# A change to a kernel

A Trainium2 kernel in raw Bass. Each change is traced through the code before it is run; then its result is given, and at the end why.

## The inputs

From the reference program:

~~~python
kernel_name = 'mk_flamingo_gated_d1_seqx_r4_4e5f4d'
~~~

The reference program's inputs, by name, type and shape:

~~~text
x: float32 [8, 256, 512]
ctx_2048: float32 [8, 256, 512]
mask_BxS2_bk0: bool [8, 256]
g_xattn: float32 [1]
g_ffn: float32 [1]
L0_ffn_w_router: float32 [8, 512]
L0_ffn_w_gate: float32 [8, 192, 512]
L0_ffn_w_up: float32 [8, 192, 512]
L0_ffn_w_down: float32 [8, 512, 192]
~~~

## The kernel

This version passes the check below. Parts that the changes do not touch are left out, as marked.

~~~python
import concourse.bass as bass
from concourse import mybir
from concourse.alu_op_type import AluOpType as ALU
from contextlib import ExitStack
B, S, D = 8, 256, 512
T = B * S
E, I = 8, 192
NTK = 16
NT = 39
NTP = 40
KC = 4
DW = 520
ROWS = T + 128
NU = 5 * E
NST = 8
SPLIT = [0, 1, 1] + [2] * 15 + [1] * 4
NUA = NU - 4
HOLD = [3, 5, 7, 9]
NXT = 7
EPS = 1e-5
RB = 6
SCALE = float(D) ** -0.5
def flamingo(nc, x, ctxn, ctxt, mask, gates, wr, wgu, wd1, wd2, cst, cstb, out):
    fp32 = mybir.dt.float32
    f32r = mybir.dt.float32r
    bf16 = mybir.dt.bfloat16
    i32 = mybir.dt.int32
    u32 = mybir.dt.uint32
    ACT = mybir.ActivationFunctionType
    AX = mybir.AxisListType
    x2s = nc.dram_tensor("x2s", [ROWS, DW], fp32, kind="Internal").ap()
    ctx = ExitStack()
    with ctx:
        def sb(name, shape, dt=fp32, where=None):
            return (where or ctx).enter_context(nc.sbuf_tensor(name, shape, dt))
        def pb(name):
            return ctx.enter_context(nc.psum_tensor(name, [128, 512], fp32))
        def sem(name):
            return ctx.enter_context(nc.semaphore(name))
        WGh = sb("WGh", [128, E, KC, 2 * I], f32r)
        WGl = sb("WGl", [128, E, KC, 2 * I], f32r)
        WD1h = sb("WD1h", [128, E, D], f32r)
        WD1l = sb("WD1l", [128, E, D], f32r)
        WD2 = sb("WD2", [128, E, D], f32r)
        WGhf = WGh[:].rearrange("p e k c -> p (e k c)")
        WGlf = WGl[:].rearrange("p e k c -> p (e k c)")
        CS = sb("CS", [128, 446])
        ident = CS[:, 0:128]
        io128 = CS[:, 128:256]
        tv = CS[:, 256:272]
        io8 = CS[:, 272:304].rearrange("p (i k e) -> p i k e", i=2, k=2)
        lte = CS[:, 320:336].rearrange("p (a e) -> p a e", a=2)
        lq = CS[:, 336:337]
        eq = CS[:, 337:338]
        rcol = CS[:, 338:339]
        eps2 = CS[:, 340:341]
        mhalf = CS[:, 341:342]
        io40 = CS[:, 342:382]
        ones64 = CS[:, 382:446]
        CB = sb("CB", [128, 272], bf16)
        tri = CB[:, 0:128]
        onesb = CB[:, 128:256]
        idb = CB[0:B, 256:264]
        ebr = CB[0:1, 264:272]
        WR = sb("WR", [128, KC, E])
        rs1 = sb("rs1", [128, 16])
        rs2 = sb("rs2", [128, 16])
        nb1 = sb("nb1", [128, 16])
        nb2 = sb("nb2", [128, 16])
        mv1 = sb("mv1", [128, 16, 2])
        mv2 = sb("mv2", [128, 16, 2])
        st = sb("st", [128, 2, 6])
        nmx = sb("nmx", [128, 16])
        rsum = sb("rsum", [128, 16])
        rinv = sb("rinv", [128, 16])
        GB = sb("GB", [128, 10])
        comb = sb("comb", [128, 16, E])
        Rn = sb("Rn", [128, 9, E], bf16)
        Rt = sb("Rt", [128, E], bf16)
        MS = sb("MS", [128, 8, 2, E], bf16)
        IXI = sb("IXI", [128, NTP], i32)
        ER = sb("ER", [1, NTP], i32)
        a = ExitStack()
        X = sb("X", [128, NXT, D], where=a)
        CT = sb("CT", [128, 2, KC, S], where=a)
        CX = sb("CX", [128, 2, 2, D], where=a)
        XL = sb("XL", [128, D], where=a)
        XLT = sb("XLT", [128, 2, KC, 128], where=a)
        P = sb("P", [128, 2, S], where=a)
        PT = sb("PT", [128, 2, 2, 128], where=a)
        Y2 = sb("Y2", [128, 2, D], where=a)
        Y2T = sb("Y2T", [128, KC, 128], where=a)
        WS = sb("WS", [128, 2, 512], where=a)
        TA = sb("TA", [128, 4, 128], f32r, where=a)
        TB = sb("TB", [128, 4, 128], f32r, where=a)
        Z = Y2[:].rearrange("p i d -> p (i d)")[:, 0:DW]
        mrow = sb("mrow", [B, S], mybir.dt.uint8, where=a)
        mbf = P[0:B, 0, :]
# ... lines 99 to 109 left out
        OH = sb("OH", [128, 2, 2, E], where=a)
        pc = sb("pc", [128, 2, 2, E], where=a)
        pr = sb("pr", [128, 2, 2, E], where=a)
        sl = sb("sl", [128, 2, 2], where=a)
        Qi = sb("Qi", [128, 2, 2], i32, where=a)
        rr = sb("rr", [128, 2, 2], where=a)
        nti = sb("nti", [128, E], i32, where=a)
        ntf = sb("ntf", [128, E], where=a)
        pn = sb("pn", [128, 2, E], where=a)
        sv = sb("sv", [128, 2], where=a)
        bad = sb("bad", [128, 1], where=a)
        jq = sb("jq", [128, 1], where=a)
        sel = sb("sel", [128, NTP], where=a)
        selE = sb("selE", [128, NTP, E], bf16, where=a)
        eq8 = lte[:, 1, :]
        Tsb = sb("Tsb", [128, 128], where=a)
        zz = P[:, 0, 0:NTP]
        a.close()
        b_ = ExitStack()
        NX = 6
        XG = sb("XG", [128, NX, DW], where=b_)
        XTh = sb("XTh", [128, 2, KC, 128], f32r, where=b_)
        XTl = sb("XTl", [128, 2, KC, 128], f32r, where=b_)
        SG = sb("SG", [128, 2, I], where=b_)
        H = sb("H", [128, 2, 256], where=b_)
        HTh = sb("HTh", [128, 2, 2, 128], f32r, where=b_)
        HTl = sb("HTl", [128, 2, 2, 128], f32r, where=b_)
        YT = sb("YT", [128, 3, D], where=b_)
        EJ = sb("EJ", [128, NTP, E], where=b_)
        cj8 = sb("cj8", [128, 2, E], where=b_)
        cj = sb("cj", [128, 4], where=b_)
        b_.close()
        A0, A1, S0, S1, PO, PL, PC, PTB = [pb(n) for n in ("A0", "A1", "S0", "S1", "PO", "PL", "PC", "PTB")]
        SC = [S0, S1]
        def LG(b):
            return PL if b < B - 1 else A0
        s_c = sem("s_c")
        s_m = sem("s_m")
        s_cb2 = sem("s_cb2")
        s_x = [sem(f"s_xb{i}") for i in range(NXT)]
        s_ct = [sem(f"s_ct{i}") for i in range(2)]
        s_cx = [sem(f"s_cx{i}") for i in range(2)]
        s_ws = [sem(f"s_ws{i}") for i in range(NST)]
        s_z = sem("s_z")
        s_zd = sem("s_zd")
        s_d = sem("s_d")
        s_gt = sem("s_gt")
# ... lines 157 to 188 left out
        s_cb = sem("s_cb")
        s_oh = sem("s_oh")
        s_tab = sem("s_tab")
        s_wh = sem("s_wh")
        s_wl = sem("s_wl")
        s_so = [sem(f"s_so{i}") for i in range(4)]
        s_sy = [sem(f"s_sy{i}") for i in range(2)]
        s_scb = sem("s_scb")
        s_cnt = sem("s_cnt")
        s_tsb = sem("s_tsb")
        s_sel = sem("s_sel")
        s_ixp = sem("s_ixp")
        s_ixi = sem("s_ixi")
        s_erp = sem("s_erp")
        s_er = sem("s_er")
        s_ejp = sem("s_ejp")
        s_ej = sem("s_ej")
        s_g = [sem(f"s_g{i}") for i in range(NX)]
        s_tx = sem("s_tx")
        s_xh = sem("s_xh")
        s_xlo = sem("s_xlo")
        s_gu = sem("s_gu")
        s_sg = sem("s_sg")
        s_h = sem("s_h")
        s_th = sem("s_th")
        s_hh = sem("s_hh")
        s_hl = sem("s_hl")
        s_dn = sem("s_dn")
        s_cj = sem("s_cj")
        s_y = sem("s_y")
        s_add = sem("s_add")
        block = ctx.enter_context(nc.Block())
        def part(u):
            return u // 5, (u % 5 if u < NU - 5 else (u - 1) % 5)
        def wunit(u):
            e, n = part(u)
            if n < 3:
                c = slice(1536 * e + 512 * n, 1536 * e + 512 * n + 512)
                return wgu[3 * e + n], WGlf[:, c].bitcast(fp32), WGhf[:, c], WGlf[:, c]
            if n == 4:
                return wd2[e], WS[:, e % 2, :], WD2[:, e, :], WD2[64:128, e, :]
            return wd1[e], WD1l[:, e, :].bitcast(fp32), WD1h[:, e, :], WD1l[:, e, :]
        def units(s):
            return range(*[min(NUA, sum(SPLIT[:max(0, n)])) for n in (s, s + 1)])
        STEPS = NTK + 9
        @block.sync
        def _(sp):
            def loadx(k):
                if k >= NXT:
                    sp.wait_ge(s_so[(k - NXT) % 4], 16 * ((k - NXT) // 4 + 1))
                    sp.wait_ge(s_y2, k - NXT + 1)
                sp.dma_start(X[:, k % NXT, :], x[k // 2][:, k % 2, :]).then_inc(s_x[k % NXT], 16)
            def loadct(b):
                if b >= 2:
                    sp.wait_ge(s_sc, 2 * (b - 1))
                sp.dma_start(CT[:, b % 2, :, :], ctxt[b]).then_inc(s_ct[b % 2], 16)
            def loadcx(b):
                if b >= 2:
                    sp.wait_ge(s_pv, 2 * (b - 1))
                sp.dma_start(CX[:, b % 2, :, :], ctxn[b]).then_inc(s_cx[b % 2], 16)
            def rows(to, k):
                return to[k // 2 * S:(k // 2 + 1) * S, :].rearrange("(p i) d -> p i d", i=2)[:, k % 2, :]
            def loadw(u):
                if part(u)[1] == 4 and u >= 10:
                    sp.wait_ge(s_wl, 5 * part(u)[0] - 5)
                sp.dma_start(wunit(u)[1], wunit(u)[0]).then_inc(s_ws[u % NST], 16)
            loadx(0)
            sp.dma_start(CS[:, :], cst).then_inc(s_c, 16)
            sp.dma_start(mrow[:], mask).then_inc(s_m, 16)
            sp.dma_start(gr[:, :], gates).then_inc(s_m, 16)
            sp.dma_start(CB[:, :], cstb).then_inc(s_cb2, 16)
            loadx(1)
            loadct(0)
            loadcx(0)
            loadx(2)
            sp.dma_start(WR[:, :, :], wr).then_inc(s_cb2, 16)
            loadx(3)
            loadct(1)
            loadcx(1)
            for u in units(1):
                loadw(u)
            for k in range(4, NXT):
                loadx(k)
            sp.wait_ge(s_z, 1)
            sp.dma_start(x2s[T:ROWS, :], Z).then_inc(s_zd, 16)
            sp.dma_start(out[T:ROWS, :], Z[:, 0:D]).then_inc(s_zd, 16)
            for s in range(STEPS + 2):
                if s % 2 == 1 and 2 <= (s + 1) // 2 < B:
                    loadct((s + 1) // 2)
                if s % 2 == 0 and 2 <= s // 2 < B:
                    loadcx(s // 2)
                if NXT <= s + 3 < NTK:
                    loadx(s + 3)
                for u in units(s + 2):
                    loadw(u)
                if s == NTK + 3:
                    for u in range(NUA, NU):
                        loadw(u)
                k = s - 4
                if 0 <= k < NTK:
                    sp.wait_ge(s_y2, k + 1)
                    sp.dma_start(rows(x2s, k)[:, 0:D], Y2[:, k % 2, :]).then_inc(s_sy[k % 2], 16)
                k = s - 3
                if 0 <= k < NTK:
                    sp.wait_ge(s_x2, k + 1)
                    sp.dma_start(rows(out, k), X[:, k % NXT, :]).then_inc(s_so[k % 4], 16)
                if s >= 9 and s % 2 == 1 and (s - 9) // 2 < B:
                    b = (s - 9) // 2
                    sp.wait_ge(s_cb, b + 1)
                    sp.dma_start(x2s[b * S:(b + 1) * S, D:DW].rearrange("(p i) d -> p i d", i=2),
                                 comb[:, 2 * b:2 * b + 2, :]).then_inc(s_scb, 16)
        @block.gpsimd
        def _(pool):
            pool.memset(Z, 0.0).then_inc(s_z, 1)
            pool.wait_ge(s_c, 16)
            last = [None]
            def settle():
                if last[0]:
                    pool.wait_ge(*last[0])
            def rstd(mv, k, rs, s_in, s_out):
                last[0] = (s_out, k + 1)
                pool.wait_ge(s_in, k + 1)
                pool.tensor_tensor(out=rs[:, k:k + 1], in0=mv[:, k, 1:2], in1=mhalf, op=ALU.pow).then_inc(s_out, 1)
            def lo(u):
                pool.wait_ge(s_wh, u + 1)
                _, raw, hi, low = wunit(u)
                half = part(u)[1] == 4
                p = slice(64, 128) if half else slice(0, 128)
                if half:
                    settle()
                pool.tensor_tensor(out=low, in0=raw[p], in1=hi[p].bitcast(fp32), op=ALU.subtract).then_inc(s_wl, 1)
                last[0] = (s_wl, u + 1)
                if half:
                    settle()
            rstd(mv1, 0, rs1, s_st1, s_rs1)
            rstd(mv1, 1, rs1, s_st1, s_rs1)
            for s in range(STEPS):
                if s != NTK + 2:
                    for u in units(s - 1)[0:1]:
                        lo(u)
                if 0 <= s - 3 < NTK:
                    rstd(mv2, s - 3, rs2, s_st2, s_rs2)
                for u in units(s - 1)[0 if s == NTK + 2 else 1:]:
                    lo(u)
                if s + 2 < NTK:
                    rstd(mv1, s + 2, rs1, s_st1, s_rs1)
            pool.wait_ge(s_ixi, 1)
            pool.wait_ge(s_zd, 32)
            pool.wait_ge(s_sy[0], 16 * 8)
            pool.wait_ge(s_sy[1], 16 * 8)
            pool.wait_ge(s_scb, 16 * 8)
            for i in range(4):
                pool.wait_ge(s_so[i], 16 * 4)
            def gather(j):
                if j >= NX:
                    pool.wait_ge(s_tx, j - NX + 1)
                    pool.wait_ge(s_cj, j - NX + 1)
                pool.indirect_dma_start(out=XG[:, j % NX, :], out_offset=None, in_=x2s,
                                        in_offset=bass.IndirectOffsetOnAxis(ap=IXI[:, j:j + 1], axis=0))\
                    .then_inc(s_g[j % NX], 16)
            for j in range(NX):
                gather(j)
            for j in range(NT):
                pool.wait_ge(s_y, j + 1)
                if j:
                    pool.wait_ge(s_add, 16 * j)
                pool.indirect_dma_start(out=out, out_offset=bass.IndirectOffsetOnAxis(ap=IXI[:, j:j + 1], axis=0),
                                        in_=YT[:, j % 3, :], in_offset=None, compute_op=ALU.add)\
                    .then_inc(s_add, 16)
                if j + NX < NT:
                    gather(j + NX)
                if j in HOLD:
                    lo(NUA + HOLD.index(j))
            pool.wait_ge(s_add, 16 * NT)
        @block.scalar
        def _(act):
            act.wait_ge(s_m, 32)
            act.activation(gt[:, :], gr[:, :], ACT.Tanh).then_inc(s_gt, 1)
            def ev1(k):
                act.wait_ge(s_t1, k + 1)
                if k >= 2:
                    act.wait_ge(s_sc, k - 1)
                act.activation(XLT[:, k % 2, :, :], A0[:, :].rearrange("p (k c) -> p k c", k=KC), ACT.Copy)\
                    .then_inc(s_xt, 1)
            def exp(k):
                act.wait_ge(s_mx, k + 1)
                if k >= 2:
                    act.wait_ge(s_tp, k - 1)
                act.activation(P[:, k % 2, :], SC[k % 2][:, 0:S], ACT.Exp, bias=nmx[:, k:k + 1], scale=SCALE,
                               accum_out=rsum[:, k:k + 1]).then_inc(s_ex, 1)
            def evp(k):
                act.wait_ge(s_tp, k + 1)
                if k >= 2:
                    act.wait_ge(s_pv, k - 1)
                act.activation(PT[:, k % 2, :, :], SC[k % 2][:, 256:512].rearrange("p (k c) -> p k c", k=2),
                               ACT.Copy).then_inc(s_pt, 1)
            def ev2(k):
                act.wait_ge(s_t2, k + 1)
                if k >= 1:
                    act.wait_ge(s_rt, k)
                act.activation(Y2T[:, :, :], A1[:, :].rearrange("p (k c) -> p k c", k=KC), ACT.Copy)\
                    .then_inc(s_y2t, 1)
            def xln(k):
                act.wait_ge(s_nb1, k + 1)
                if k:
                    act.wait_ge(s_t1, k)
                act.activation(XL[:, :], X[:, k % NXT, :], ACT.Identity, bias=nb1[:, k:k + 1],
                               scale=rs1[:, k:k + 1]).then_inc(s_xl, 1)
            def x2ln(k):
                act.wait_ge(s_nb2, k + 1)
                if k == 0:
                    act.wait_ge(s_zd, 32)
                if k >= 2:
                    act.wait_ge(s_t2, k - 1)
                    act.wait_ge(s_sy[k % 2], 16 * (k // 2))
                act.activation(Y2[:, k % 2, :], X[:, k % NXT, :], ACT.Identity, bias=nb2[:, k:k + 1],
                               scale=rs2[:, k:k + 1]).then_inc(s_y2, 1)
            def hi(u):
                act.wait_ge(s_ws[u % NST], 16 * (u // NST + 1))
                act.activation(wunit(u)[2], wunit(u)[1], ACT.Copy).then_inc(s_wh, 1)
            xln(0)
            for s in range(STEPS):
                if 0 <= s - 4 < NTK:
                    ev2(s - 4)
                if s < NTK:
                    ev1(s)
                if s + 1 < NTK:
# ... lines 416 to 432 left out
            act.wait_ge(s_ixi, 1)
            act.activation(EJ[:, :, :], PL[:, 0:NTP * E].rearrange("p (j e) -> p j e", e=E), ACT.Copy,
                           scale=GB[:, 8:9])\
                .then_inc(s_ej, 1)
            def xhi(j):
                act.wait_ge(s_tx, j + 1)
                if j >= 2:
                    act.wait_ge(s_gu, j - 1)
                act.activation(XTh[:, j % 2, :, :], (A0, A1)[j % 2][:, :].rearrange("p (k c) -> p k c", k=KC),
                               ACT.Copy).then_inc(s_xh, 1)
            def silu(j):
                act.wait_ge(s_gu, j + 1)
                if j >= 2:
                    act.wait_ge(s_h, j - 1)
                act.activation(SG[:, j % 2, :], SC[j % 2][:, 0:I], ACT.Silu).then_inc(s_sg, 1)
            def hhi(j):
                act.wait_ge(s_th, j + 1)
                if j >= 2:
                    act.wait_ge(s_dn, j - 1)
                act.activation(HTh[:, j % 2, :, :], (PC, PTB)[j % 2][:, 0:256].rearrange("p (k c) -> p k c", k=2),
                               ACT.Copy).then_inc(s_hh, 1)
            def yev(j):
                act.wait_ge(s_dn, j + 1)
                act.wait_ge(s_cj, j + 1)
                if j >= 3:
                    act.wait_ge(s_add, 16 * (j - 2))
                act.activation(YT[:, j % 3, :], (PO, PL)[j % 2][:, :], ACT.Copy, scale=cj[:, j % 4:j % 4 + 1])\
                    .then_inc(s_y, 1)
            xhi(0)
            for j in range(NT + 1):
                if j < NT:
                    silu(j)
                if j + 1 < NT:
                    xhi(j + 1)
                if j >= 1:
                    yev(j - 1)
                if j < NT:
                    hhi(j)
                if j + 1 in HOLD:
                    hi(NUA + HOLD.index(j + 1))
        @block.vector
        def _(dve):
            chain = [0]
            def link(ins):
                chain[0] += 1
                ins.then_inc(s_d, 1)
                dve.wait_ge(s_d, chain[0])
            dve.memset(MS[:, :, :, :], 0.0).then_inc(s_ms0, 1)
            dve.memset(Rn[:, 0, :], 0.0).then_inc(s_rn, 1)
            link(dve.memset(gv[:, :], 0.0))
            def mark(ins):
                chain[0] += 1
                ins.then_inc(s_d, 1)
                return chain[0]
            def need(n):
                dve.wait_ge(s_d, n)
            def stats(src, mv, k, s_out):
                n = mark(dve.bn_stats(st[:, k % 2, :], src))
                yield
                need(n)
                n = mark(dve.bn_aggr(mv[:, k, :], st[:, k % 2, :]))
                yield
                need(n)
                dve.tensor_scalar(mv[:, k, 1:2], mv[:, k, 1:2], EPS, None, ALU.add).then_inc(s_out, 1)
                yield
            def st1(k):
                dve.wait_ge(s_x[k % NXT], 16 * (k // NXT + 1))
                yield from stats(X[:, k % NXT, :], mv1, k, s_st1)
            def nbias(mv, rs, nb, k, s_in, s_out):
                dve.wait_ge(s_in, k + 1)
                dve.tensor_scalar(nb[:, k:k + 1], mv[:, k, 0:1], rs[:, k:k + 1], -1.0, ALU.mult, ALU.mult)\
                    .then_inc(s_out, 1)
                yield
            def rowmax(k):
                dve.wait_ge(s_sc, k + 1)
                n = mark(dve.reduce_max(nmx[:, k:k + 1], SC[k % 2][:, 0:S], AX.X))
                yield
                need(n)
                dve.tensor_scalar(nmx[:, k:k + 1], nmx[:, k:k + 1], -SCALE, None, ALU.mult).then_inc(s_mx, 1)
                yield
            done = {}
            def norm(k):
                if k == 0:
                    dve.wait_ge(s_gb, 1)
                    dve.tensor_copy(GB[:, :], PC[:, 0:10]).then_inc(s_gbc, 1)
                    dve.wait_ge(s_gbc, 1)
                dve.wait_ge(s_ex, k + 1)
                n = mark(dve.reciprocal(rinv[:, k:k + 1], rsum[:, k:k + 1]))
                yield
                need(n)
                n = mark(dve.tensor_tensor(rinv[:, k:k + 1], rinv[:, k:k + 1], GB[:, k // 2:k // 2 + 1], ALU.mult))
                done[k] = n
                yield
            def x2(k):
                need(done[k])
                dve.wait_ge(s_pv, k + 1)
                xt = X[:, k % NXT, :]
                dve.scalar_tensor_tensor(out=xt, in0=PO[:, :], scalar=rinv[:, k:k + 1], in1=xt,
                                         op0=ALU.mult, op1=ALU.add).then_inc(s_x2, 1)
                yield
                dve.wait_ge(s_x2, k + 1)
                yield from stats(xt, mv2, k, s_st2)
            def top2(b):
                dve.wait_ge(s_rt, 2 * b + 2)
                for i in range(2):
                    n = mark(dve.max(out=mx[:, i, :], in_=LG(b)[:, 8 * i:8 * i + 8]))
                    yield
                need(n)
# ... lines 541 to 550 left out
            def ranks(b):
                dve.wait_ge(s_lc, b + 1)
                n = mark(dve.tensor_tensor(OH[:, :, :, :], io8,
                                           ix[:, :, 0:2].unsqueeze(3).to_broadcast([128, 2, 2, E]), ALU.is_equal))
                yield
                need(n)
                dve.tensor_tensor(MS[:, b, :, :], OH[:, :, 0, :], OH[:, :, 1, :], ALU.add).then_inc(s_ms, 1)
                yield
                if b >= RB:
                    return
                dve.wait_ge(s_ms, b + 1)
                dve.wait_ge(s_rn, b + 1)
                n = mark(dve.tensor_tensor(Rt[:, :], Rn[:, b, :], MS[:, b, 0, :], ALU.add))
                yield
                need(n)
                dve.tensor_tensor(Rn[:, b + 1, :], Rt[:, :], MS[:, b, 1, :], ALU.add).then_inc(s_rn, 1)
                yield
            def slots(b):
                dve.wait_ge(s_cum, b + 1)
                dve.tensor_tensor(pr[:, :, :, :], OH[:, :, :, :],
                                  PC[:, 0:16].rearrange("p (i e) -> p i e", i=2).unsqueeze(2)
                                  .to_broadcast([128, 2, 2, E]), ALU.mult).then_inc(s_cr, 1)
                yield
                dve.wait_ge(s_cr, b + 1)
                n = mark(dve.reduce_sum(sl[:, :, :], pr[:, :, :, :], AX.X))
                yield
                need(n)
                n = mark(dve.tensor_scalar(Qi[:, :, :], sl[:, :, :], 1.0 / 128, -0.49609375, ALU.mult, ALU.add))
                yield
                need(n)
# ... lines 581 to 585 left out
                dve.tensor_tensor(TA[:, :, :], io128.unsqueeze(1).to_broadcast([128, 4, 128]),
                                  Qi[:, :, :].rearrange("p i k -> p (i k)").unsqueeze(2).to_broadcast([128, 4, 128]),
                                  ALU.is_equal)
                yield
                need(n)
                for i in range(2):
                    for k in range(2):
                        dve.tensor_scalar(TB[:, 2 * i + k, :], io128, rr[:, i, k:k + 1],
                                          tv[:, 2 * b + i:2 * b + i + 1], ALU.is_equal, ALU.mult).then_inc(s_oh, 1)
                        yield
            def coefs(b):
                dve.wait_ge(s_e2, b + 1)
                n = mark(dve.tensor_scalar(den[:, :, :], e2[:, :, :], 1.0, None, ALU.add))
                yield
                need(n)
                n = mark(dve.reciprocal(cc[:, :, 0:1], den[:, :, :]))
                yield
                need(n)
                n = mark(dve.tensor_tensor(cc[:, :, 1:2], cc[:, :, 0:1], e2[:, :, :], ALU.mult))
                yield
                need(n)
                n = mark(dve.tensor_tensor(pc[:, :, :, :], OH[:, :, :, :],
                                           cc[:, :, :].unsqueeze(3).to_broadcast([128, 2, 2, E]), ALU.mult))
                yield
                need(n)
                dve.tensor_tensor(comb[:, 2 * b:2 * b + 2, :], pc[:, :, 0, :], pc[:, :, 1, :], ALU.add)\
                    .then_inc(s_cb, 1)
                yield
            def tiles():
                dve.wait_ge(s_cnt, 1)
                n = mark(dve.tensor_scalar(nti[:, :], PL[:, 0:8], 1.0 / 128, 0.49609375, ALU.mult, ALU.add))
                yield
                need(n)
# ... lines 619 to 621 left out
                n = mark(dve.tensor_tensor(pn[:, :, :], lte, ntf[:, :].unsqueeze(1).to_broadcast([128, 2, E]),
                                           ALU.mult))
                yield
                need(n)
                n = mark(dve.reduce_sum(sv[:, :], pn[:, :, :], AX.X))
                yield
                need(n)
                n = mark(dve.tensor_scalar(bad[:, :], sv[:, 1:2], lq, 1000.0, ALU.is_le, ALU.mult))
                yield
                need(n)
                n = mark(dve.scalar_tensor_tensor(out=jq[:, :], in0=sv[:, 0:1], scalar=lq, in1=bad[:, :],
                                                  op0=ALU.add, op1=ALU.add))
                yield
                need(n)
                dve.tensor_scalar(sel[:, :], io40, jq[:, 0:1], None, ALU.is_equal).then_inc(s_sel, 1)
                yield
            def braid(p, q):
                for _ in p:
                    next(q, None)
                    yield
                yield from q
            def queue(*parts):
                for p in parts:
                    yield from p
            side = []
            def weave(main, every):
                def step():
                    while side:
                        if next(side[0], side) is not side:
                            return
                        side.pop(0)
# ... lines 653 to 662 left out
            dve.wait_ge(s_m, 32)
            link(dve.tensor_scalar(mbf, mrow[:, :], 1e30, -1e30, ALU.mult, ALU.add))
            for _ in nbias(mv1, rs1, nb1, 0, s_rs1, s_nb1):
                pass
            link(dve.tensor_reduce(va[:, :], mrow[:, :], AX.X, ALU.max))
            dve.tensor_scalar(mb[:, :], mbf, va[:, 0:1], None, ALU.mult).then_inc(s_mb, 1)
            dve.wait_ge(s_gt, 1)
            link(dve.tensor_scalar(gv[:, 0:8], ident[0:B, 0:B], va[:, 0:1], gt[:, 0:1], ALU.mult, ALU.mult))
            dve.tensor_scalar(gv[:, 8:9], ident[0:B, 0:1], gt[:, 1:2], None, ALU.mult).then_inc(s_gv, 1)
            for _ in queue(st1(1), nbias(mv1, rs1, nb1, 1, s_rs1, s_nb1)):
                pass
# ... lines 674 to 691 left out
                if s >= 6 and s % 2 == 0 and (s - 6) // 2 < B - 1:
                    side.append(ranks((s - 6) // 2))
                if s == 2 * B + 4:
                    side.append(braid(slots(B - 2), queue(top2(B - 1), braid(ranks(B - 1), coefs(B - 1)))))
                if s >= 7 and s % 2 == 1 and (s - 7) // 2 < B - 1:
                    side.append(coefs((s - 7) // 2))
                if s == 2 * B + 6:
                    side[:] = [braid(queue(*side), tiles())]
                weave(queue(*main), (s >= NTK) + (s >= NTK + 3))
            dve.wait_ge(s_sel, 1)
            dve.tensor_tensor(selE[:, :, :], sel[:, :].unsqueeze(2).to_broadcast([128, NTP, E]),
                              eq8.unsqueeze(1).to_broadcast([128, NTP, E]), ALU.mult).then_inc(s_sel, 1)
            dve.wait_ge(s_tab, B)
            dve.tensor_copy(Tsb[:, :], PTB[:, 0:128]).then_inc(s_sel, 1)
            dve.wait_ge(s_ixp, 1)
            link(dve.tensor_scalar(zz, PC[:, 0:NTP], 0.0, rcol, ALU.is_equal, ALU.mult))
            dve.scalar_tensor_tensor(out=IXI[:, :], in0=PC[:, 0:NTP], scalar=float(T), in1=zz,
                                     op0=ALU.add, op1=ALU.add).then_inc(s_ixi, 1)
            dve.wait_ge(s_erp, 1)
            dve.tensor_copy(ER[:, :], PO[0:1, 0:NTP]).then_inc(s_er, 1)
            dve.wait_ge(s_ej, 1)
            def xlo(j):
                dve.wait_ge(s_xh, j + 1)
                dve.tensor_tensor(XTl[:, j % 2, :, :], (A0, A1)[j % 2][:, :].rearrange("p (k c) -> p k c", k=KC),
                                  XTh[:, j % 2, :, :].bitcast(fp32), ALU.subtract).then_inc(s_xlo, 1)
            def mul(j):
                dve.wait_ge(s_sg, j + 1)
                if j >= 2:
                    dve.wait_ge(s_th, j - 1)
                dve.tensor_tensor(H[:, j % 2, 0:I], SG[:, j % 2, :], SC[j % 2][:, I:2 * I], ALU.mult)
                dve.tensor_tensor(H[:, j % 2, I:256], SG[:, j % 2, 128:I], SC[j % 2][:, I + 128:2 * I], ALU.mult)\
                    .then_inc(s_h, 1)
            def hlo(j):
                dve.wait_ge(s_hh, j + 1)
                dve.tensor_tensor(HTl[:, j % 2, :, :],
                                  (PC, PTB)[j % 2][:, 0:256].rearrange("p (k c) -> p k c", k=2),
                                  HTh[:, j % 2, :, :].bitcast(fp32), ALU.subtract).then_inc(s_hl, 1)
            def coef(j):
                if j >= 4:
                    dve.wait_ge(s_y, j - 3)
                link(dve.tensor_tensor(cj8[:, j % 2, :], XG[:, j % NX, D:DW], EJ[:, j, :], ALU.mult))
                dve.reduce_sum(cj[:, j % 4:j % 4 + 1], cj8[:, j % 2, :], AX.X).then_inc(s_cj, 1)
            xlo(0)
            for j in range(NT):
                mul(j)
                if j + 1 < NT:
                    xlo(j + 1)
                dve.wait_ge(s_g[j % NX], 16 * (j // NX + 1))
# ... lines 740 to 742 left out
        def _(pe):
            def warm(n, m=CB[:, 0:128]):
                for _ in range(n):
                    pe.matmul(S0[:, 0:128], m, m, start=True, stop=True)
            def t1(k):
                pe.wait_ge(s_xl, k + 1)
                if k:
                    pe.wait_ge(s_xt, k)
                for c in range(KC):
                    m = pe.transpose(A0[:, 128 * c:128 * c + 128], XL[:, 128 * c:128 * c + 128], ident)
                m.then_inc(s_t1, 1)
            def tp(k):
                pe.wait_ge(s_ex, k + 1)
                for c in range(2):
                    m = pe.transpose(SC[k % 2][:, 256 + 128 * c:384 + 128 * c],
                                     P[:, k % 2, 128 * c:128 * c + 128], ident)
                m.then_inc(s_tp, 1)
            def score(k):
                b = k // 2
                pe.wait_ge(s_xt, k + 1)
                pe.wait_ge(s_ct[b % 2], 16 * (b // 2 + 1))
                if k >= 2:
                    pe.wait_ge(s_pt, k - 1)
                pe.matmul(SC[k % 2][:, 0:S], idb[:, b:b + 1].to_broadcast([B, 128]), mb[:, :], start=True, stop=False)
                for c in range(KC):
                    m = pe.matmul(SC[k % 2][:, 0:S], XLT[:, k % 2, c, :], CT[:, b % 2, c, :],
                                  start=False, stop=(c == KC - 1))
                m.then_inc(s_sc, 1)
            def pv(k):
                b = k // 2
                pe.wait_ge(s_pt, k + 1)
                pe.wait_ge(s_cx[b % 2], 16 * (b // 2 + 1))
                if k:
                    pe.wait_ge(s_x2, k)
                for c in range(2):
                    m = pe.matmul(PO[:, :], PT[:, k % 2, c, :], CX[:, b % 2, c, :], start=(c == 0), stop=(c == 1))
                m.then_inc(s_pv, 1)
            def t2(k):
                pe.wait_ge(s_y2, k + 1)
                if k:
                    pe.wait_ge(s_y2t, k)
                for c in range(KC):
                    m = pe.transpose(A1[:, 128 * c:128 * c + 128], Y2[:, k % 2, 128 * c:128 * c + 128], ident)
                m.then_inc(s_t2, 1)
            def rt(k):
                pe.wait_ge(s_y2t, k + 1)
                b, i = k // 2, k % 2
                if b == B - 1:
                    pe.wait_ge(s_xt, NTK)
                elif i == 0 and b:
                    pe.wait_ge(s_lc, b)
                for c in range(KC):
                    m = pe.matmul(LG(b)[:, 8 * i:8 * i + 8], Y2T[:, c, :], WR[:, c, :], start=(c == 0), stop=(c == KC - 1))
                m.then_inc(s_rt, 1)
            def cum(b):
# ... lines 798 to 803 left out
                for i in range(2):
                    o = PC[:, 8 * i:8 * i + 8]
                    pe.matmul(o, tri, MS[:, b, i, :], start=True, stop=False)
                    pe.matmul(o, onesb[0:1, :], ebr, start=False, stop=False)
# ... lines 808 to 813 left out
            def tab(b):
                for n in range(4):
                    pe.wait_ge(s_oh, 4 * b + n + 1)
                    m = pe.matmul(PTB[:, 0:128], TA[:, n, :], TB[:, n, :], start=(b == 0 and n == 0),
                                  stop=(b == B - 1 and n == 3))
                m.then_inc(s_tab, 1)
            zeros = MS[:, :, :, :].rearrange("p b i e -> p (b i e)")
            pe.wait_ge(s_ms0, 1)
            pe.wait_ge(s_c, 16)
            for s in range(STEPS):
                if s < NTK:
                    t1(s)
                if s == 0:
                    warm(20, zeros)
                if 0 <= s - 2 < NTK:
                    tp(s - 2)
# ... lines 830 to 834 left out
                if s == 1:
                    pe.wait_ge(s_gv, 1)
                    for h in range(2):
                        m = pe.matmul(PC[64 * h:64 * h + 64, 0:10], ones64[0:B, :], gv[:, :], start=True, stop=True)
                    m.then_inc(s_gb, 1)
                late = s >= NTK
# ... lines 841 to 855 left out
                if s == 2 * B + 5:
                    pe.wait_ge(s_ms, B)
                    pe.wait_ge(s_lc, B - 1)
                    for t in range(2 * RB, 2 * B):
                        pe.matmul(PL[:, 0:8], onesb, MS[:, t // 2, t % 2, :], start=(t == 2 * RB), stop=False)
                    pe.matmul(PL[:, 0:8], onesb, Rn[:, RB, :], start=False, stop=True).then_inc(s_cnt, 1)
                if s >= 9 and s % 2 == 1 and (s - 9) // 2 < B:
                    if s == 2 * B + 7:
                        pe.wait_ge(s_sel, 1)
                        pe.wait_ge(s_x2, NTK)
                        pe.matmul(PO[0:1, 0:NTP], eq, sel[:, :], start=True, stop=True).then_inc(s_erp, 1)
                    tab((s - 9) // 2)
            pe.wait_ge(s_sel, 3)
            pe.matmul(PC[:, 0:NTP], Tsb[:, :], sel[:, :], start=True, stop=True).then_inc(s_ixp, 1)
            pe.matmul(PL[:, 0:NTP * E], onesb, selE[:, :, :].rearrange("p j e -> p (j e)"), start=True, stop=True)\
                .then_inc(s_ejp, 1)
            warm(32)
            pe.wait_ge(s_er, 1)
            pe.wait_ge(s_wl, NUA)
            pe.wait_ge(s_ixi, 1)
            def expert(j):
                return pe.value_load(ER[0:1, j:j + 1], min_val=0, max_val=E - 1)
            def tx(j):
                pe.wait_ge(s_g[j % NX], 16 * (j // NX + 1))
                if j >= 2:
                    pe.wait_ge(s_xlo, j - 1)
                for c in range(KC):
                    m = pe.transpose((A0, A1)[j % 2][:, 128 * c:128 * c + 128],
                                     XG[:, j % NX, 128 * c:128 * c + 128], ident)
                m.then_inc(s_tx, 1)
            def gu(j, e):
                if j >= 2:
                    pe.wait_ge(s_h, j - 1)
                o = SC[j % 2][:, 0:2 * I]
                pe.wait_ge(s_xh, j + 1)
                for c in range(KC):
                    pe.matmul(o, XTh[:, j % 2, c, :], WGh[:, bass.ds(e, 1), c, :], start=(c == 0), stop=False)
                    pe.matmul(o, XTh[:, j % 2, c, :], WGl[:, bass.ds(e, 1), c, :], start=False, stop=False)
                pe.wait_ge(s_xlo, j + 1)
                for c in range(KC):
                    m = pe.matmul(o, XTl[:, j % 2, c, :], WGh[:, bass.ds(e, 1), c, :], start=False, stop=(c == KC - 1))
                m.then_inc(s_gu, 1)
            def th(j):
                pe.wait_ge(s_h, j + 1)
                if j >= 2:
                    pe.wait_ge(s_hl, j - 1)
                o = (PC, PTB)[j % 2]
                for c in range(2):
                    m = pe.transpose(o[:, 128 * c:128 * c + 128], H[:, j % 2, 128 * c:128 * c + 128], ident)
                m.then_inc(s_th, 1)
            def down(j, e):
                o = (PO, PL)[j % 2][:, :]
                if j >= 2:
                    pe.wait_ge(s_y, j - 1)
# ... lines 910 to 919 left out
            tx(0)
            prev, e = None, expert(0)
            for j in range(NT + 1):
                if j == NTK:
                    pe.wait_ge(s_wl, NU)
                if j < NT:
                    gu(j, e)
                    nxt = expert(j + 1) if j + 1 < NT else None
                if j + 1 < NT:
                    tx(j + 1)
                if j >= 1:
                    down(j - 1, prev)
                if j < NT:
                    th(j)
                    prev, e = e, nxt
def _consts():
    import numpy as np
    c = np.zeros((128, 446), np.float32)
    p = np.arange(128)
    c[:, 0:128] = np.eye(128)
    c[:, 128:256] = p[None, :]
    for k in range(16):
        c[:, 256 + k] = (k // 2) * 256 + 2 * p + k % 2 - 2048
    c[:, 272:304] = np.tile(np.arange(8), 4)[None, :]
    c[:, 320:328] = np.arange(8)[None, :] < (p // 16)[:, None]
    c[:, 328:336] = np.arange(8)[None, :] == (p // 16)[:, None]
    c[:, 336] = p % 16
    c[:, 337] = p // 16
    c[:, 338] = p
    c[:, 341] = -0.5
    c[:, 342:382] = np.arange(40)[None, :]
    c[:, 382:446] = 1.0
    return c
def kernel(**inputs):
    import numpy as np
    import concourse.bacc as bacc
    from concourse.bass_utils import run_bass_kernel_spmd
    g = {k: np.asarray(v) for k, v in inputs.items()}
    x = np.ascontiguousarray(g["x"].reshape(B, 128, 2, D))
    ctx = g["ctx_2048"].reshape(B, 128, 2, D)
    ctxn = np.ascontiguousarray(ctx)
    ctxt = np.ascontiguousarray(ctx.reshape(B, 128, 2, KC, 128).transpose(0, 4, 3, 2, 1).reshape(B, 128, KC, S))
    mask = np.ascontiguousarray(g["mask_BxS2_bk0"].reshape(B, 128, 2).transpose(0, 2, 1))
    gates = np.concatenate([g["g_xattn"].reshape(1, 1), g["g_ffn"].reshape(1, 1)], axis=1)
    gates = np.ascontiguousarray(np.repeat(gates, B, axis=0))
    wr = np.ascontiguousarray(g["L0_ffn_w_router"].reshape(E, KC, 128).transpose(2, 1, 0))
    wgu = np.concatenate([g["L0_ffn_w_gate"], g["L0_ffn_w_up"]], axis=1)
    wgu = wgu.reshape(E, 2 * I, KC, 128).transpose(3, 0, 2, 1).reshape(128, 24, 512)
    wgu = np.ascontiguousarray(wgu.transpose(1, 0, 2))
    wd = g["L0_ffn_w_down"].transpose(0, 2, 1)
    wd1 = np.ascontiguousarray(wd[:, 0:128, :])
    wd2 = np.ascontiguousarray(np.concatenate([wd[:, 128:192, :], wd[:, 128:192, :]], axis=1))
    cb = np.zeros((128, 272), np.float32)
    cb[:, 0:128] = np.triu(np.ones((128, 128)), 1)
    cb[:, 128:256] = 1.0
    cb[0:8, 256:264] = np.eye(8)
    cb[0, 264:272] = np.arange(8) * 2048
    bf = mybir.dt.np(mybir.dt.bfloat16)
    arrays = {
        "x": x, "ctxn": ctxn, "ctxt": ctxt, "mask": mask.reshape(B, S), "gates": gates, "wr": wr,
        "wgu": wgu, "wd1": wd1, "wd2": wd2, "cst": _consts(), "cstb": cb.astype(bf),
    }
    nc = bacc.Bacc("TRN2", target_bir_lowering=False, num_devices=1)
    feed, args = {}, []
    for name, v in arrays.items():
        feed[f"in_{name}"] = v
        args.append(nc.dram_tensor(f"in_{name}", v.shape, mybir.dt.from_np(v.dtype), kind="ExternalInput").ap())
    args.append(nc.dram_tensor("out_0", (ROWS, D), mybir.dt.float32, kind="ExternalOutput").ap())
    flamingo(nc, *args)
    r = run_bass_kernel_spmd(nc, [feed], core_ids=[0])
    return r.results[0]["out_0"][0:T].reshape(B, S, D)
~~~

## The check

Each version is built for the chip and then run in the instruction-level simulator with its race detector on. The run must end, and the outputs must be finite and agree with the reference within bounds. A version can fail by a data race, a semaphore race, a deadlock, NaN or inf, wrong values, a read of memory that it has not written, or a refusal by the build. The simulator fills memory that was never written with NaN and refuses most reads of bytes that still belong to an earlier tile.

## Change 1, to the kernel above

~~~diff
--- before.py
+++ after.py
@@ -10,7 +10,8 @@
 NTP = 40
 KC = 4
 DW = 520
-ROWS = T + 128
+NB = 5
+ROWS = T + 128 * NB
 NU = 5 * E
 NST = 8
 SPLIT = [0, 1, 1] + [2] * 15 + [1] * 4
@@ -44,7 +45,7 @@
         WD2 = sb("WD2", [128, E, D], f32r)
         WGhf = WGh[:].rearrange("p e k c -> p (e k c)")
         WGlf = WGl[:].rearrange("p e k c -> p (e k c)")
-        CS = sb("CS", [128, 446])
+        CS = sb("CS", [128, 525])
         ident = CS[:, 0:128]
         io128 = CS[:, 128:256]
         tv = CS[:, 256:272]
@@ -56,6 +57,8 @@
         eps2 = CS[:, 340:341]
         mhalf = CS[:, 341:342]
         io40 = CS[:, 342:382]
+        padr = CS[:, 446:486]
+        bit = CS[:, 486:525]
         ones64 = CS[:, 382:446]
         CB = sb("CB", [128, 272], bf16)
         tri = CB[:, 0:128]
@@ -80,6 +83,9 @@
         MS = sb("MS", [128, 8, 2, E], bf16)
         IXI = sb("IXI", [128, NTP], i32)
         ER = sb("ER", [1, NTP], i32)
+        TF = sb("TF", [1, 39])
+        TW = sb("TW", [1, 39])
+        TN = sb("TN", [1, 3], i32)
         a = ExitStack()
         X = sb("X", [128, NXT, D], where=a)
         CT = sb("CT", [128, 2, KC, S], where=a)
@@ -134,10 +140,10 @@
         H = sb("H", [128, 2, 256], where=b_)
         HTh = sb("HTh", [128, 2, 2, 128], f32r, where=b_)
         HTl = sb("HTl", [128, 2, 2, 128], f32r, where=b_)
-        YT = sb("YT", [128, 3, D], where=b_)
         EJ = sb("EJ", [128, NTP, E], where=b_)
         cj8 = sb("cj8", [128, 2, E], where=b_)
         cj = sb("cj", [128, 4], where=b_)
+        YT = sb("YT", [128, NB, D], where=b_)
         b_.close()
         A0, A1, S0, S1, PO, PL, PC, PTB = [pb(n) for n in ("A0", "A1", "S0", "S1", "PO", "PL", "PC", "PTB")]
         SC = [S0, S1]
@@ -201,6 +207,7 @@
         s_ixi = sem("s_ixi")
         s_erp = sem("s_erp")
         s_er = sem("s_er")
+        s_tn = sem("s_tn")
         s_ejp = sem("s_ejp")
         s_ej = sem("s_ej")
         s_g = [sem(f"s_g{i}") for i in range(NX)]
@@ -216,7 +223,7 @@
         s_dn = sem("s_dn")
         s_cj = sem("s_cj")
         s_y = sem("s_y")
-        s_add = sem("s_add")
+        s_add = [sem(f"s_add{i}") for i in range(NB)]
         block = ctx.enter_context(nc.Block())
         def part(u):
             return u // 5, (u % 5 if u < NU - 5 else (u - 1) % 5)
@@ -270,8 +277,10 @@
             for k in range(4, NXT):
                 loadx(k)
             sp.wait_ge(s_z, 1)
-            sp.dma_start(x2s[T:ROWS, :], Z).then_inc(s_zd, 16)
-            sp.dma_start(out[T:ROWS, :], Z[:, 0:D]).then_inc(s_zd, 16)
+            for i in range(NB):
+                r = slice(T + 128 * i, T + 128 * i + 128)
+                sp.dma_start(x2s[r, :], Z).then_inc(s_zd, 16)
+                sp.dma_start(out[r, :], Z[:, 0:D]).then_inc(s_zd, 16)
             for s in range(STEPS + 2):
                 if s % 2 == 1 and 2 <= (s + 1) // 2 < B:
                     loadct((s + 1) // 2)
@@ -333,7 +342,7 @@
                 if s + 2 < NTK:
                     rstd(mv1, s + 2, rs1, s_st1, s_rs1)
             pool.wait_ge(s_ixi, 1)
-            pool.wait_ge(s_zd, 32)
+            pool.wait_ge(s_zd, 32 * NB)
             pool.wait_ge(s_sy[0], 16 * 8)
             pool.wait_ge(s_sy[1], 16 * 8)
             pool.wait_ge(s_scb, 16 * 8)
@@ -346,20 +355,29 @@
                 pool.indirect_dma_start(out=XG[:, j % NX, :], out_offset=None, in_=x2s,
                                         in_offset=bass.IndirectOffsetOnAxis(ap=IXI[:, j:j + 1], axis=0))\
                     .then_inc(s_g[j % NX], 16)
+            def landed(n):
+                for i in range(NB):
+                    if (n + NB - 1 - i) // NB:
+                        pool.wait_ge(s_add[i], 16 * ((n + NB - 1 - i) // NB))
+            def fence(j):
+                with pool.If((turns[(j - 1) // 13] & (1 << (j - 1) % 13)) != 0):
+                    landed(j)
             for j in range(NX):
                 gather(j)
+            pool.wait_ge(s_tn, 1)
+            turns = [pool.value_load(TN[0:1, g:g + 1], min_val=0, max_val=(1 << 13) - 1) for g in range(3)]
             for j in range(NT):
                 pool.wait_ge(s_y, j + 1)
                 if j:
-                    pool.wait_ge(s_add, 16 * j)
+                    fence(j)
                 pool.indirect_dma_start(out=out, out_offset=bass.IndirectOffsetOnAxis(ap=IXI[:, j:j + 1], axis=0),
-                                        in_=YT[:, j % 3, :], in_offset=None, compute_op=ALU.add)\
-                    .then_inc(s_add, 16)
+                                        in_=YT[:, j % NB, :], in_offset=None, compute_op=ALU.add)\
+                    .then_inc(s_add[j % NB], 16)
                 if j + NX < NT:
                     gather(j + NX)
                 if j in HOLD:
                     lo(NUA + HOLD.index(j))
-            pool.wait_ge(s_add, 16 * NT)
+            landed(NT)
         @block.scalar
         def _(act):
             act.wait_ge(s_m, 32)
@@ -397,7 +415,7 @@
             def x2ln(k):
                 act.wait_ge(s_nb2, k + 1)
                 if k == 0:
-                    act.wait_ge(s_zd, 32)
+                    act.wait_ge(s_zd, 32 * NB)
                 if k >= 2:
                     act.wait_ge(s_t2, k - 1)
                     act.wait_ge(s_sy[k % 2], 16 * (k // 2))
@@ -454,9 +472,9 @@
             def yev(j):
                 act.wait_ge(s_dn, j + 1)
                 act.wait_ge(s_cj, j + 1)
-                if j >= 3:
-                    act.wait_ge(s_add, 16 * (j - 2))
-                act.activation(YT[:, j % 3, :], (PO, PL)[j % 2][:, :], ACT.Copy, scale=cj[:, j % 4:j % 4 + 1])\
+                if j >= NB:
+                    act.wait_ge(s_add[j % NB], 16 * (j // NB))
+                act.activation(YT[:, j % NB, :], (PO, PL)[j % 2][:, :], ACT.Copy, scale=cj[:, j % 4:j % 4 + 1])\
                     .then_inc(s_y, 1)
             xhi(0)
             for j in range(NT + 1):
@@ -704,11 +722,17 @@
             dve.wait_ge(s_tab, B)
             dve.tensor_copy(Tsb[:, :], PTB[:, 0:128]).then_inc(s_sel, 1)
             dve.wait_ge(s_ixp, 1)
-            link(dve.tensor_scalar(zz, PC[:, 0:NTP], 0.0, rcol, ALU.is_equal, ALU.mult))
+            link(dve.scalar_tensor_tensor(out=zz, in0=PC[:, 0:NTP], scalar=0.0, in1=padr, op0=ALU.is_equal,
+                                          op1=ALU.mult))
             dve.scalar_tensor_tensor(out=IXI[:, :], in0=PC[:, 0:NTP], scalar=float(T), in1=zz,
                                      op0=ALU.add, op1=ALU.add).then_inc(s_ixi, 1)
             dve.wait_ge(s_erp, 1)
             dve.tensor_copy(ER[:, :], PO[0:1, 0:NTP]).then_inc(s_er, 1)
+            dve.wait_ge(s_er, 1)
+            link(dve.tensor_tensor(TF[:, :], ER[:, 1:40], ER[:, 0:39], ALU.not_equal))
+            link(dve.tensor_tensor(TW[:, :], TF[:, :], bit[0:1, :], ALU.mult))
+            link(dve.reduce_sum(TF[:, 0:3], TW[:, :].rearrange("p (g b) -> p g b", g=3), AX.X))
+            dve.tensor_copy(TN[:, :], TF[:, 0:3]).then_inc(s_tn, 1)
             dve.wait_ge(s_ej, 1)
             def xlo(j):
                 dve.wait_ge(s_xh, j + 1)
@@ -934,7 +958,7 @@
                     prev, e = e, nxt
 def _consts():
     import numpy as np
-    c = np.zeros((128, 446), np.float32)
+    c = np.zeros((128, 525), np.float32)
     p = np.arange(128)
     c[:, 0:128] = np.eye(128)
     c[:, 128:256] = p[None, :]
@@ -949,6 +973,8 @@
     c[:, 341] = -0.5
     c[:, 342:382] = np.arange(40)[None, :]
     c[:, 382:446] = 1.0
+    c[:, 446:486] = p[:, None] + 128 * (np.arange(40) % NB)[None, :]
+    c[:, 486:525] = 2.0 ** (np.arange(39) % 13)[None, :]
     return c
 def kernel(**inputs):
     import numpy as np
~~~

### Trace

1. Hunks in order.
   - `NB = 5`; `ROWS` goes from 2176 to 2688 rows of `x2s` and `out`.
   - `CS` widens from 446 to 525 columns, with views `padr` 446:486 and `bit` 486:525.
   - New persistent tiles `TF`, `TW` [1,39] fp32 and `TN` [1,3] i32.
   - `YT` goes to 5 slots and moves to the end of the second scope, so `EJ`, `cj8` and `cj` shift down.
   - New semaphore `s_tn`; `s_add` becomes five semaphores.
   - Five pairs of zero-fill DMAs replace one; the two `s_zd` waits become 160.
   - Pool: `landed`, `fence`, the `TN` loads, and adds on `s_add[j % NB]`.
   - Scalar: `yev` uses slot `j % NB`.
   - Vector: `zz` uses `padr`; four new instructions build `TN`.
   - Constants fill the new columns.

2. Constants and shapes. 446+40 = 486 and 486+39 = 525, so views, host array and `CS` agree. `padr[p,j] = p + 128*(j % 5)` has maximum 127+512 = 639, and 2048+639 = 2687 < 2688. The host still slices `[0:T]`. Every index is in bounds.

3. Zero fill. Five pairs at +16 each give 160 = `32 * NB`. Both printed consumers, Pool before the gathers and `x2ln(0)` before overwriting `Y2` (the alias `Z`), wait for the full count. All pad rows of `x2s` are therefore written before a gather reads them.

4. Pad indices. `zz` takes one PSUM input (`PC`) and one SBUF input (`padr`), which is legal on Vector. An empty slot has `PC` = 0. Real entries are token-2048, from -2048 to -1, so none is mistaken for a pad. `IXI` becomes 2048 + p + 128*(j%5). `link` orders the write of `zz` before its read.

5. `TN`. `ER` is written by `tensor_copy(...).then_inc(s_er, 1)`, and Vector then waits on `s_er`. `TF[i]` is `ER[i+1] != ER[i]`. `TW` scales it by 2^(i%13), and the sum over 3 groups of 13 is at most 8191, exact in fp32 and equal to the `max_val`. Each step is linked. `reduce_sum` overwrites `TF[:,0:3]` only after `TW` has finished reading it. `TN` carries `s_tn`, and Pool waits 1 before its loads. Tile j tests group (j-1)//13, bit (j-1)%13: j=1 is group 0 bit 0, j=14 is group 1 bit 0, j=38 is group 2 bit 11. The indices match.

6. Can the wait on `s_tn` close a cycle? Vector needs `s_erp`, which Tensor posts inside its step loop before `s_ixp`. Nothing there needs Pool's adds. The first six gathers are issued before that wait. No cycle.

7. `landed(n)`. Count for semaphore i is (n+4-i)//5. n=1 gives 1,0,0,0,0; n=7 gives 2,2,1,1,1; n=39 gives 8,8,8,8,7, total 39. These are the adds issued before tile n.

8. Can two DMAs share an `s_add[i]` in flight? Add 5 follows `s_y >= 6`, and `yev(5)` waits `s_add[0] >= 16*(5//5)` = 16. `yev(38)` waits `s_add[3] >= 112`, the seven adds 3,8,...,33. So each semaphore has one DMA in flight, which meets the Trainium skill's rule of one semaphore per in-flight slot. The same wait protects `YT` slot reuse.

9. Do unfenced adds touch the same rows? The Trainium skill says an accumulate beside another access of the same bytes loses writes, so this decides values. Without a change of expert, tiles j-1 and j hold different slots of one expert. `ranks` and `slots` are partly left out; `OH` compares with two top-2 indices, so a token enters an expert once, and real rows are disjoint. On a change, `landed(j)` waits for all earlier adds, so no earlier expert's add remains in flight. Unused tiles have a zero `sel` column, so expert 0, and contain only pads. Coming after expert 7 they are fenced; otherwise pads differ anyway by j%5.

10. Pad rows of j and j+5 coincide. `yev(j+5)` waits for add j, and Pool waits for that `s_y`. Ordered even when the branch is not taken. Within a DMA p differs, so no row repeats.

11. The branch. `pool.If((turns & const) != 0)` contains only waits, and no semaphore increment is skipped. If not taken, the missing waits are the ones steps 9 and 10 show unneeded. Whether the detector sees exact rows of an indirect DMA is not settled by the printed lines; the address trace gives disjoint rows.

12. Does the layout move reach live bytes? First-scope offsets: X 0, CT 14336, CX 22528, XL 30720, XLT 32768, P 36864, PT 38912, Y2 40960. Second scope: XG 12480 bytes, XTh and XTl to 20672, SG to 22208, H to 24256, HTh and HTl to 28352. So EJ is 28352-29632, cj8 and cj end at 29712, and YT spans about 29712-39952.
   EJ lies over CX slot 1, last read by `pv(15)`. Scalar writes it after `s_ixi`, which Vector posts after `s_pv` reached 16 in `x2`. `cj` is Vector's own write, later still.
   YT slot 3 spans about 35856-37904 and covers `zz` in P. `yev(3)` runs after Scalar's `s_ixi` wait, and the increment of `s_ixi` is on the reader of `zz`. PT and XLT were read by matmuls before that. Closed.

13. Space. Weights 147456; CS 2100; CB 544; WR 128; `rs`/`nb` 256; `mv` 256; st 48; nmx, rsum, rinv 192; GB 40; comb 512; Rn 144; Rt 16; MS 256; IXI and ER 320; TF, TW, TN 324: total 152592. First scope printed: 14336+8192+8192+2048+4096+2048+2048+4096+2048+4096+2048+2048 = 55296, plus mrow 256 and the small ones 1888. That makes 210032 of about 212,800, leaving about 2,800. The left-out declarations include `mb` and small tiles; their total cannot be formed, but `mb` as 256 fp32 would be 1024, and the other names used (`mx`, `ix`, `cc`, `gv` and others) are tiny. The change adds about 640 bytes to the peak, since the second scope (about 39952) stays below the first. It appears to fit, narrowly; alignment is unknown.

14. Remaining waits. The removed `s_add >= 16*j` was also the order among adds, replaced in steps 7 to 10. The end waits `landed(NT)` for all 39. HOLD's `lo` units keep their `s_wh` waits, and Scalar issues each `hi` one turn earlier without needing later adds.

15. Forecast. No certain fault was found. The riskiest new access is the overlapping accumulate into `out`; it is closed by `landed(j)` at each expert change, and for pads by `act.wait_ge(s_add[j % NB], 16 * (j // NB))`. The residual doubts are the narrow space and how the detector treats indirect rows. The change is expected to pass.

Verdict before the run: it passes the check (chance of passing: 77 in 100).

### Result

The version passed the check. It also gave the right result on a Trainium2 chip.

## Why change 1 passed

A near version failed with a semaphore race:

~~~text
SemaphoreRace: Pool (I-463) waits for semaphore $197 s_add >= 32, which can be met by Pool (I-444) (incremented it to 32) and also by Pool (I-454) (incremented it to 48): on hardware the wait may pass after either.
~~~

From that version to this one (the hunks that bear on the fault; 11 others are left out):

~~~diff
--- before.py
+++ after.py
@@ -217,5 +224,5 @@
         s_cj = sem("s_cj")
         s_y = sem("s_y")
-        s_add = sem("s_add")
+        s_add = [sem(f"s_add{i}") for i in range(NB)]
         block = ctx.enter_context(nc.Block())
         def part(u):
@@ -347,18 +356,27 @@
                                         in_offset=bass.IndirectOffsetOnAxis(ap=IXI[:, j:j + 1], axis=0))\
                     .then_inc(s_g[j % NX], 16)
+            def landed(n):
+                for i in range(NB):
+                    if (n + NB - 1 - i) // NB:
+                        pool.wait_ge(s_add[i], 16 * ((n + NB - 1 - i) // NB))
+            def fence(j):
+                with pool.If((turns[(j - 1) // 13] & (1 << (j - 1) % 13)) != 0):
+                    landed(j)
             for j in range(NX):
                 gather(j)
+            pool.wait_ge(s_tn, 1)
+            turns = [pool.value_load(TN[0:1, g:g + 1], min_val=0, max_val=(1 << 13) - 1) for g in range(3)]
             for j in range(NT):
                 pool.wait_ge(s_y, j + 1)
                 if j:
-                    pool.wait_ge(s_add, 16 * max(1, j - 1))
+                    fence(j)
                 pool.indirect_dma_start(out=out, out_offset=bass.IndirectOffsetOnAxis(ap=IXI[:, j:j + 1], axis=0),
-                                        in_=YT[:, j % 3, :], in_offset=None, compute_op=ALU.add)\
-                    .then_inc(s_add, 16)
+                                        in_=YT[:, j % NB, :], in_offset=None, compute_op=ALU.add)\
+                    .then_inc(s_add[j % NB], 16)
                 if j + NX < NT:
                     gather(j + NX)
                 if j in HOLD:
                     lo(NUA + HOLD.index(j))
-            pool.wait_ge(s_add, 16 * NT)
+            landed(NT)
         @block.scalar
         def _(act):
@@ -455,7 +473,7 @@
                 act.wait_ge(s_dn, j + 1)
                 act.wait_ge(s_cj, j + 1)
-                if j >= 3:
-                    act.wait_ge(s_add, 16 * (j - 2))
-                act.activation(YT[:, j % 3, :], (PO, PL)[j % 2][:, :], ACT.Copy, scale=cj[:, j % 4:j % 4 + 1])\
+                if j >= NB:
+                    act.wait_ge(s_add[j % NB], 16 * (j // NB))
+                act.activation(YT[:, j % NB, :], (PO, PL)[j % 2][:, :], ACT.Copy, scale=cj[:, j % 4:j % 4 + 1])\
                     .then_inc(s_y, 1)
             xhi(0)
@@ -705,9 +723,15 @@
             dve.tensor_copy(Tsb[:, :], PTB[:, 0:128]).then_inc(s_sel, 1)
             dve.wait_ge(s_ixp, 1)
-            link(dve.tensor_scalar(zz, PC[:, 0:NTP], 0.0, rcol, ALU.is_equal, ALU.mult))
+            link(dve.scalar_tensor_tensor(out=zz, in0=PC[:, 0:NTP], scalar=0.0, in1=padr, op0=ALU.is_equal,
+                                          op1=ALU.mult))
             dve.scalar_tensor_tensor(out=IXI[:, :], in0=PC[:, 0:NTP], scalar=float(T), in1=zz,
                                      op0=ALU.add, op1=ALU.add).then_inc(s_ixi, 1)
             dve.wait_ge(s_erp, 1)
             dve.tensor_copy(ER[:, :], PO[0:1, 0:NTP]).then_inc(s_er, 1)
+            dve.wait_ge(s_er, 1)
+            link(dve.tensor_tensor(TF[:, :], ER[:, 1:40], ER[:, 0:39], ALU.not_equal))
+            link(dve.tensor_tensor(TW[:, :], TF[:, :], bit[0:1, :], ALU.mult))
+            link(dve.reduce_sum(TF[:, 0:3], TW[:, :].rearrange("p (g b) -> p g b", g=3), AX.X))
+            dve.tensor_copy(TN[:, :], TF[:, 0:3]).then_inc(s_tn, 1)
             dve.wait_ge(s_ej, 1)
             def xlo(j):
~~~

The easiest place to break was the overlap of accumulating DMAs into `out`. The near version kept one `s_add` and waited `16 * max(1, j - 1)`. At j=3 that is 32, while adds 1 and 2 may both be in flight. The message says the wait for 32 can be met by I-444 (to 32) and also by I-454 (to 48). At 16 per add, starting from add 0, those are adds 1 and 2, which share the semaphore. Add 2, which the wait does not count, is ordered neither after that wait nor after add 1. The Trainium skill's DMA page gives a sufficient remedy: one semaphore per in-flight slot.

This version gives add j its own `s_add[j % NB]`. `act.wait_ge(s_add[j % NB], 16 * (j // NB))` in `yev` holds tile j until add j-5 has landed, and Pool issues add j only after `s_y` reaches j+1. So each semaphore has one add in flight, and every wait in `landed` names the full count issued on it.

Rows are the second risk: the skill says an accumulate loses writes beside another access of the same bytes. `fence(j)` waits for all earlier adds where `ER` changes, so two experts' adds never overlap. Within one expert real rows are disjoint, as far as the printed `OH` shows, and pads repeat only after five tiles, behind the `yev` wait.

The trace in hindsight. The forecast was right. Step 8 decided it: one add in flight per semaphore, with `yev(38)` waiting for 7 × 16 = 112 on `s_add[3]`. Steps 7, 9 and 10 supply the exact counts and the row argument. One remark in step 9 is false: it says `ranks` is partly left out, but `ranks` is printed whole. The step's conclusion stands. Step 9 rested partly on the left-out lines before `ranks`, since no printed line writes `ix`, and on those inside `slots`; step 13 rested on left-out declarations. The pass settles that the tiles fit and, for the simulator, that its detector accepts the adds without a fence inside one expert's run; the stated chip run separately gave the right result. That the near version's add left in flight across an expert change would lose a sum is not run.

To carry over. When DMAs that used to be serialized on one semaphore are allowed to overlap, check at every wait that each increment it does not count is ordered after the wait or after the increments it counts (at most one DMA in flight per semaphore is enough), and that accumulates still in flight together touch no common row.
